# A change to a kernel

A Trainium2 kernel in Tile. Each change is traced through the code before it is run; then its result is given, and at the end why.

## The reference

~~~python
import numpy as np
import jax
import jax.numpy as jnp
def _softmax(x, axis=-1):
    return jax.nn.softmax(x, axis=axis)
def _gelu(x):
    return jax.nn.gelu(x, approximate=True)
def _silu(x):
    return jax.nn.silu(x)
def _sigmoid(x):
    return jax.nn.sigmoid(x)
def _layernorm(x, axis=-1, eps=1e-5):
    m = jnp.mean(x, axis=axis, keepdims=True)
    v = jnp.var(x, axis=axis, keepdims=True)
    return (x - m) / jnp.sqrt(v + eps)
def _scatter_add(tgt, idx, src, axis=0):
    return tgt.at[idx].add(src)
def _segment_sum(src, seg, n):
    return jax.ops.segment_sum(src, seg, n)
kernel_name = 'mk_adj_resnorm_d2_adj_128_096363'
def setup_inputs(seed: int = 0):
    np.random.seed(seed)
    _w = jnp.asarray
    def _rec_inputs():
        import jax
        import jax.numpy as jnp
        _gk = jax.random.key(seed)
        x = -6.503e-05 + 0.07158 * jax.random.normal(jax.random.fold_in(_gk, 1), (2708, 128), jnp.float32)
        _w = (1.0 + jnp.arange(2708, dtype=jnp.float32)) ** -0.5
        _w = _w / _w.mean()
        _pij = jnp.clip(0.0014771 * _w[:, None] * _w[None, :], 0.0, 1.0)
        _a = jax.random.uniform(jax.random.fold_in(_gk, 2), (2708, 2708)) < _pij
        _a = jnp.logical_or(_a, jnp.eye(2708, dtype=bool))
        _af = _a.astype(jnp.float32)
        _af = _af / jnp.maximum(_af.sum(-1, keepdims=True), 1.0)
        adj = _af
        return x, adj
    x, adj = _rec_inputs()
    def _L0_gnn_setup():
        import jax, jax.numpy as jnp
        import numpy as np
        EPS = 1e-05
        MIN_NORM = 1e-15
        def _norm(x):
            return jnp.maximum(jnp.linalg.norm(x, axis=-1, keepdims=True), MIN_NORM)
        def _artanh(x):
            return jnp.arctanh(jnp.clip(x, -1.0 + EPS, 1.0 - EPS))
        def expmap0(u):
            un = _norm(u)
            return jnp.tanh(un) * u / un
        def logmap0(y):
            yn = _norm(y)
            return _artanh(yn) * y / yn
        def mobius_matvec(W, x):
            mx = x @ W
            xn = _norm(x)
            mxn = _norm(mx)
            res = jnp.tanh(mxn / xn * _artanh(xn)) * mx / mxn
            zero = jnp.all(mx == 0.0, axis=-1, keepdims=True)
            return jnp.where(zero, 0.0, res)
        def mobius_scalar_mul(r, x):
            xn = _norm(x)
            return jnp.tanh(r * _artanh(xn)) * x / xn
        def _clamp_abs(x, eps=1e-10):
            return jnp.where(x >= 0.0, jnp.maximum(x, eps), jnp.minimum(x, -eps))
        key = jax.random.key(seed)
        k1, k2, k3 = jax.random.split(key, 3)
        N, D_IN, D_OUT = (8192, 128, 128)
        AVG_DEG = 64.0
        v = 0.1 * jax.random.normal(k1, (N, D_IN), dtype=jnp.float32)
        X = expmap0(v)
        mask = (jax.random.uniform(k2, (N, N)) < AVG_DEG / N).astype(jnp.float32)
        mask = mask + jnp.eye(N, dtype=jnp.float32)
        A_hat = mask / mask.sum(-1, keepdims=True)
        W = jax.random.uniform(k3, (D_IN, D_OUT), dtype=jnp.float32)
        return {'X': X, 'A_hat': A_hat, 'W': W}
    _L0_gnn_all = _L0_gnn_setup()
    _L0_gnn_in = {k: v for k, v in _L0_gnn_all.items() if k in ('W', )}
    del _L0_gnn_all
    def _L1_gnn_setup():
        import jax, jax.numpy as jnp
        import numpy as np
        LN_EPS = 1e-05
        key = jax.random.key(seed)
        ks = jax.random.split(key, 6)
        N, D = (1024, 128)
        return {'node_feats': jax.random.normal(ks[0], (N, D), dtype=jnp.float32), 'adj': jax.random.uniform(ks[1], (N, N), dtype=jnp.float32), 'msg_w': jax.random.normal(ks[2], (D, 2 * D), dtype=jnp.float32) * 0.05, 'msg_b': jax.random.normal(ks[3], (D,), dtype=jnp.float32) * 0.05, 'upd_w': jax.random.normal(ks[4], (D, 2 * D), dtype=jnp.float32) * 0.05, 'upd_b': jax.random.normal(ks[5], (D,), dtype=jnp.float32) * 0.05, 'ln_w': jnp.ones((D,), dtype=jnp.float32), 'ln_b': jnp.zeros((D,), dtype=jnp.float32)}
    _L1_gnn_all = _L1_gnn_setup()
    _L1_gnn_in = {k: v for k, v in _L1_gnn_all.items() if k in ('msg_w', 'msg_b', 'upd_w', 'upd_b', 'ln_w', 'ln_b', )}
    del _L1_gnn_all
    return {
        "x": x,
        "adj": adj,
        "L0_gnn_W": _L0_gnn_in["W"],
        "L1_gnn_msg_w": _L1_gnn_in["msg_w"],
        "L1_gnn_msg_b": _L1_gnn_in["msg_b"],
        "L1_gnn_upd_w": _L1_gnn_in["upd_w"],
        "L1_gnn_upd_b": _L1_gnn_in["upd_b"],
        "L1_gnn_ln_w": _L1_gnn_in["ln_w"],
        "L1_gnn_ln_b": _L1_gnn_in["ln_b"],
    }
def reference(x, adj, L0_gnn_W, L1_gnn_msg_w, L1_gnn_msg_b, L1_gnn_upd_w, L1_gnn_upd_b, L1_gnn_ln_w, L1_gnn_ln_b):
    import jax
    import jax.numpy as jnp
    def _L0_gnn_ref(X, A_hat, W):
        import jax, jax.numpy as jnp
        import numpy as np
        EPS = 1e-05
        MIN_NORM = 1e-15
        def _norm(x):
            return jnp.maximum(jnp.linalg.norm(x, axis=-1, keepdims=True), MIN_NORM)
        def _artanh(x):
            return jnp.arctanh(jnp.clip(x, -1.0 + EPS, 1.0 - EPS))
        def expmap0(u):
            un = _norm(u)
            return jnp.tanh(un) * u / un
        def logmap0(y):
            yn = _norm(y)
            return _artanh(yn) * y / yn
        def mobius_matvec(W, x):
            mx = x @ W
            xn = _norm(x)
            mxn = _norm(mx)
            res = jnp.tanh(mxn / xn * _artanh(xn)) * mx / mxn
            zero = jnp.all(mx == 0.0, axis=-1, keepdims=True)
            return jnp.where(zero, 0.0, res)
        def mobius_scalar_mul(r, x):
            xn = _norm(x)
            return jnp.tanh(r * _artanh(xn)) * x / xn
        def _clamp_abs(x, eps=1e-10):
            return jnp.where(x >= 0.0, jnp.maximum(x, eps), jnp.minimum(x, -eps))
        XW = mobius_matvec(W, X)
        sq = jnp.sum(XW * XW, axis=-1, keepdims=True)
        gamma = 2.0 / jnp.maximum(1.0 - sq, EPS)
        nominator = A_hat @ (gamma * XW)
        denominator = _clamp_abs(A_hat @ (gamma - 1.0))
        two_mean = nominator / denominator
        m = mobius_scalar_mul(0.5, two_mean)
        r = A_hat.sum(-1, keepdims=True)
        AXW = mobius_scalar_mul(r, m)
        return expmap0(jax.nn.relu(logmap0(AXW)))
    def _L1_gnn_ref(node_feats, adj, msg_w, msg_b, upd_w, upd_b, ln_w, ln_b):
        import jax, jax.numpy as jnp
        import numpy as np
        LN_EPS = 1e-05
        D = node_feats.shape[-1]
        s = node_feats @ msg_w[:, :D].T
        d = node_feats @ msg_w[:, D:].T
        messages = jax.nn.gelu(s[:, None, :] + d[None, :, :] + msg_b, approximate=False)
        aggregated = jnp.einsum('ijd,ij->id', messages, adj)
        combined = jnp.concatenate([node_feats, aggregated], axis=-1)
        new_feats = combined @ upd_w.T + upd_b
        h = jax.nn.gelu(new_feats, approximate=False) + node_feats
        mu = jnp.mean(h, axis=-1, keepdims=True)
        var = jnp.var(h, axis=-1, keepdims=True)
        return (h - mu) / jnp.sqrt(var + LN_EPS) * ln_w + ln_b
    x = _layernorm(x + _L0_gnn_ref(x, adj, L0_gnn_W), axis=-1)
    x = _layernorm(x + _L1_gnn_ref(x, adj, L1_gnn_msg_w, L1_gnn_msg_b, L1_gnn_upd_w, L1_gnn_upd_b, L1_gnn_ln_w, L1_gnn_ln_b), axis=-1)
    return x
~~~

## The kernel

This version passes the check below. Parts that the changes do not touch are left out, as marked.

~~~python
from contextlib import ExitStack
import numpy as np
import concourse.bass as bass
import concourse.tile as tile
from concourse import mybir
from concourse.masks import make_identity
from concourse._compat import with_exitstack
F32 = mybir.dt.float32
U32 = mybir.dt.uint32
BF16 = mybir.dt.bfloat16
I32 = mybir.dt.int32
AF = mybir.ActivationFunctionType
OP = mybir.AluOpType
AX = mybir.AxisListType
P = 128
BALL_EPS = 1e-5
MIN_NORM = 1e-15
DEN_EPS = 1e-10
LN_EPS = 1e-5
MAGIC = 1597463007.0
FAR = 6.103033
BREAKS = (11, 18)
CHUNKS = [(0, 16), (16, 22)]
GROUPS = [(0, 8), (8, 6), (14, 4), (18, 2), (20, 2)]
EARLY = 8
SPLIT = 16
RING = 7
def group_of(b):
    if b == 0:
        return [
            [(0, 1, 8), (1, 2, 8)],
            [(2, 4, 8), (4, 6, 4), (6, 8, 4)],
            [(8, 10, 4), (10, 12, 4), (12, 14, 4), (14, 16, 4)],
            [(16, 19, 4), (19, 22, 4)],
        ]
    s = [4, 2, 2, 1] if b == 1 else [2, 1, 1, 1] if b < 9 else [1] * 4
    return [[(0, 4, s[0]), (4, 8, s[1]), (8, 16, s[2]), (16, 22, s[3])]]
TILES = [6, 6, 5, 3, 8, 7, 5, 5, 4, 4, 4, 4, 4, 3, 3, 4, 3, 3, 3, 3, 3, 3, 3, 2, 1]
LATE = [0, 0, 0, 3, 2, 3, 2, 2, 1, 1, 2, 2, 2, 1, 1, 2, 1, 1, 2, 1, 2, 2, 2, 1, 1]
SPAN = 8192.0
def lists():
    out, t, c = [], 0, 0
    for b in range(22):
        for groups in group_of(b):
            n, late = TILES[len(out)], LATE[len(out)]
            wa = 8 * sum(g[2] for g in groups if g[0] < SPLIT)
            wb = 8 * sum(g[2] for g in groups if g[0] >= SPLIT)
            wa, wb = wa + 8 * (wa > 0), wb + 8 * (wb > 0)
            out.append((b, groups, c, wa, wb, t, n, late))
            t += n
            c += wa + wb
    return out, t, c
# ... lines 53 to 63 left out
):
    nc = tc.nc
    N, D = adj.shape[0], P
    assert N % 2 == 0
    NB = (N + P - 1) // P
    NP = NB * P
    rows = [min(P, N - b * P) for b in range(NB)]
    full = NB if rows[-1] == P else NB - 1
    LISTS, NT, NC = lists()
    CMAX = max(v[3] + v[4] for v in LISTS)
    NL = len(LISTS)
    TMAX = max(TILES)
    const = ctx.enter_context(tc.tile_pool(name="const", bufs=1))
    big = ctx.enter_context(tc.tile_pool(name="big", bufs=1))
    sc = ctx.enter_context(tc.tile_pool(name="sc", bufs=1))
    ps = ctx.enter_context(tc.tile_pool(name="ps", bufs=2, space=bass.MemoryType.PSUM))
    pk = const.tile([P, pack.shape[1]], F32, name="pk")
    nc.scalar.dma_start(pk, pack)
    w0_sb, wT, rowvec, o = pk[:, :D], pk[:, D : 5 * D].rearrange("p (i d) -> p i d", d=D), {}, 5 * D
    for name in ("ub", "lw", "lb", "mbr"):
        rowvec[name] = pk[:, o : o + D]
        o += D
    mb, dg = pk[:, o : o + 1], pk[:, o + 1 : o + 1 + NB]
    xT = big.tile([P, NP], F32, name="xT")
    x_sb = big.tile([P, NB, D], F32, name="x_sb")
# ... lines 89 to 92 left out
    ident = const.tile([P, P], F32, name="ident")
    make_identity(nc, ident)
    ones = const.tile([P, P], F32, name="ones")
    nc.gpsimd.memset(ones, 1.0)
    nhalf = const.tile([P, 1], F32, name="nhalf")
    nc.gpsimd.memset(nhalf, -0.5)
    ones_b = const.tile([P, P], BF16, name="ones_b")
    nc.gpsimd.memset(ones_b, 1.0)
    tri = const.tile([P, P], BF16, name="tri")
    nc.gpsimd.affine_select(
        tri, ones_b, pattern=[[1, P]], compare_op=OP.is_gt, fill=0.0, base=0, channel_multiplier=-1
    )
    loose = dict(allow_small_or_imprecise_dtypes=True)
    iota = const.tile([P, TMAX * P], F32, name="iota")
    nc.gpsimd.iota(iota, pattern=[[1, TMAX * P]], base=0, channel_multiplier=0, **loose)
    iotaN = const.tile([P, P], F32, name="iotaN")
    nc.gpsimd.tensor_scalar(iotaN, iota[:, :P], float(N), 1.0, op0=OP.mult, op1=OP.add)
    nc.gpsimd.tensor_scalar_add(iota, iota, 0.5)
    place = const.tile([P, TMAX], F32, name="place")
    nc.gpsimd.iota(place, pattern=[[P, TMAX]], base=1, channel_multiplier=1, **loose)
    nc.gpsimd.tensor_scalar(place, place, SPAN, float(SPLIT * P), op0=OP.mult, op1=OP.add)
    zs = []
    for i in range(2):
        z = const.tile([P, CMAX + 1], F32, name=f"z{i}")
        nc.gpsimd.iota(z[:, 0:1], pattern=[[0, 1]], base=0, channel_multiplier=1, **loose)
        nc.gpsimd.tensor_scalar(z[:, 0:1], z[:, 0:1], float(N), 1.0, op0=OP.mult, op1=OP.add)
        zs.append(z)
    key = const.tile([P, SPLIT], I32, name="key")
    nc.gpsimd.iota(key, pattern=[[-1, SPLIT]], base=127 + 23, channel_multiplier=0)
    nc.vector.tensor_scalar(key, key, 23, None, op0=OP.logical_shift_left)
    kd = const.tile([P, SPLIT, P], BF16, name="kd")
    nc.gpsimd.affine_select(
        kd,
        key.bitcast(F32).unsqueeze(2).to_broadcast([P, SPLIT, P]),
        pattern=[[0, SPLIT], [-1, P]],
        compare_op=OP.is_equal,
        fill=0.0,
        base=0,
        channel_multiplier=1,
    )
    mrow = const.tile([1, 4, P], BF16, name="mrow")
    nc.gpsimd.iota(mrow, pattern=[[0, 4], [-1, P]], base=P, channel_multiplier=0, **loose)
    R = big.tile([P, NT, P], F32, name="R")
    J = const.tile([P, NT], U32, name="J")
    V = const.tile([P, NT], F32, name="V")
    rid = const.tile([P, NT], F32, name="rid")
    top = const.tile([P, NC], F32, name="top")
    limit = const.tile([P, NT], F32, name="limit")
    nc.gpsimd.memset(limit, N - 1.0)
    for _, _, _, wa, wb, t0, n, late in LISTS:
        if n > late:
            nc.gpsimd.memset(limit[:, t0 : t0 + n - late], SPLIT * P - 1.0)
    deg = const.tile([P, NL, 3], F32, name="deg")
    nc.gpsimd.memset(deg, 0.0)
    oe = const.tile([P, NL, 2], F32, name="oe")
    signs = const.tile([P, NB], F32, name="signs")
    poss = const.tile([P, NL], F32, name="poss")
    cap = const.tile([P, NL], F32, name="cap")
    least = const.tile([P, NL], F32, name="least")
    for l, (_, _, _, wa, wb, _, n, late) in enumerate(LISTS):
        nc.gpsimd.memset(cap[:, l : l + 1], float(n * P))
        nc.gpsimd.memset(least[:, l : l + 1], float((n - late) * P if wa and wb else 0))
    of_block = {b: [l for l, v in enumerate(LISTS) if v[0] == b] for b in range(NB)}
    def gather(o, src, at):
        nc.gpsimd.indirect_dma_start(
            out=o, out_offset=None, in_=src, in_offset=bass.IndirectOffsetOnAxis(ap=at, axis=0)
        )
    mx = big.tile([P, NB, D], F32, name="mx")
    y = big.tile([P, NB, D + 2], F32, name="y")
    nom = big.tile([P, NB, D + 2], F32, name="nom")
    def bank(name, bufs=2):
        return ps.tile([P, 512], F32, name=name, bufs=bufs)
    def flat(t):
        return t.rearrange("p b d -> p (b d)")
    def wide(t, n):
        return t.unsqueeze(1).to_broadcast([P, n, D])
    count = [0]
    def cols(n):
        count[0] += 1
        return sc.tile([P, n], F32, name=f"c{count[0]}")
    def rsqrt(v, n, pool=None):
        if pool is None:
            h, t, o = cols(n).bitcast(I32), cols(n), cols(n)
        else:
            h = pool.tile([P, n], I32, name="rh")
            t = pool.tile([P, n], F32, name="rt")
            o = pool.tile([P, n], F32, name="ro")
        nc.vector.tensor_scalar(h, v.bitcast(I32), 1, None, op0=OP.arith_shift_right)
        nc.vector.tensor_scalar(o.bitcast(I32), h, -1.0, MAGIC, op0=OP.mult, op1=OP.add)
        for _ in range(3):
            nc.vector.tensor_mul(t, o, o)
            nc.vector.scalar_tensor_tensor(t, t, -0.5, v, op0=OP.mult, op1=OP.mult)
            nc.vector.scalar_tensor_tensor(o, t, 1.5, o, op0=OP.add, op1=OP.mult)
        return o
    def root(ss, n):
        a, o = cols(n), cols(n)
        nc.vector.tensor_scalar_max(a, ss, MIN_NORM * MIN_NORM)
        q = rsqrt(a, n)
        nc.vector.tensor_mul(o, a, q)
        return o, q
    def artanh(v, n):
# ... lines 194 to 207 left out
        return p
    def touch(func, after):
        nc.scalar.activation(cols(1), after[:, 0:1], func)
    stream = ctx.enter_context(tc.tile_pool(name="stream", bufs=2))
    small = ctx.enter_context(tc.tile_pool(name="small", bufs=2))
    edge = ctx.enter_context(tc.tile_pool(name="edge", bufs=2))
    fin = ctx.enter_context(tc.tile_pool(name="fin", bufs=2))
    ss_x, ss_m = cols(NB), cols(NB)
    touch(AF.Ln, ones)
    quads = [(g, min(4, NB - g)) for g in range(0, NB, 4)]
    for g, n in quads:
        mp = bank("kx")
# ... lines 220 to 222 left out
        setup = nc.scalar.copy(flat(mx[:, g : g + n, :]), mp[:, : n * P])
        t = small.tile([P, 4, D], F32, name="work", bufs=3)
        nc.vector.tensor_mul(t[:, :n, :], mx[:, g : g + n, :], mx[:, g : g + n, :])
        nc.vector.tensor_reduce(ss_m[:, g : g + n], t[:, :n, :], axis=AX.X, op=OP.add)
    for b in range(NB):
        t = small.tile([P, D], F32, name="junk")
        setup = nc.scalar.activation(t, x_sb[:, b, :], AF.Square, accum_out=ss_x[:, b : b + 1])
# ... lines 230 to 246 left out
    nc.vector.memset(y[:, :, D + 1 : D + 2], 1.0)
    nc.vector.tensor_scalar(y[:, :, D], v, 2.0, -1.0, op0=OP.mult, op1=OP.add)
    for g, n in quads:
        nc.vector.tensor_mul(
            y[:, g : g + n, :D], mx[:, g : g + n, :], c[:, g : g + n].unsqueeze(2).to_broadcast([P, n, D])
        )
    ss, ssp = cols(NB), cols(NB)
    def layer0(b):
        aT = stream.tile([P, NB, P], F32, name="aT")
        nc.sync.dma_start(aT, adj_t[b])
        sgn = stream.tile([P, NB, P], BF16, name="sgn", bufs=1)
        nc.scalar.activation(sgn, aT, AF.Sign, accum_out=signs[:, b : b + 1])
        op = bank("mp")
        for j in range(NB):
            if j in BREAKS:
                yield
            nc.tensor.matmul(
                op[:, : D + 2], lhsT=aT[:, j, :], rhs=y[:, j, :], start=(j == 0), stop=(j == NB - 1)
            )
        nc.vector.scalar_tensor_tensor(
            nom[:, b, :], y[:, b, :], dg[:, b : b + 1], op[:, : D + 2], op0=OP.mult, op1=OP.add
        )
        v, t = nom[:, b, :D], small.tile([P, D], F32, name="junk")
        nc.scalar.activation(t, v, AF.Square, accum_out=ss[:, b : b + 1])
        t = small.tile([P, D], F32, name="junk_p", bufs=1)
        nc.vector.scalar_tensor_tensor(
            t, v, 0.0, v, op0=OP.max, op1=OP.mult, accum_out=ssp[:, b : b + 1]
        )
        yield sgn
    def keys(l, sgn):
        b, groups, c0, wa, wb, *_ = LISTS[l]
        w = len(groups) * P
        kp = bank("kx")
        nc.tensor.matmul(
            kp[:, :w], lhsT=ones_b[0:1, :], rhs=mrow.rearrange("p g m -> p (g m)")[:, :w], start=True, stop=False
        )
        for i, (j0, j1, _) in enumerate(groups):
            for j in range(j0, j1):
                q = j if j0 < SPLIT else j - SPLIT + 10
                nc.tensor.matmul(
                    kp[:, i * P : (i + 1) * P], lhsT=sgn[:, j, :], rhs=kd[:, q, :], start=False,
                    stop=(i == len(groups) - 1 and j == j1 - 1),
                )
        c = c0 + 8 * (wa > 0)
        for i, (_, _, S) in enumerate(groups):
            seg = kp[:, i * P : (i + 1) * P].rearrange("p (m s) -> p s m", s=S)
            for s in range(S):
                nc.vector.max(top[:, c : c + 8], seg[:, s, :])
                c += 8
        t = small.tile([P, 4 * P], BF16, name="junk_s", bufs=1)
        nc.scalar.activation(t[:, :w], kp[:, :w], AF.Sign, accum_out=poss[:, l : l + 1])
    EXP = 0x7F800000
    def extract(l):
        b, groups, c0, wa, wb, t0, n, late = LISTS[l]
        C = wa + wb
        def tmp(name, dt=F32, w=CMAX):
            return small.tile([P, w], dt, name=name)[:, :C]
# ... lines 304 to 306 left out
        nc.vector.tensor_scalar(
            lead.bitcast(I32)[:, u0:u1], tk.bitcast(I32)[:, u0:u1], EXP, None, op0=OP.bitwise_and
        )
        nc.vector.tensor_tensor(rest[:, u0:u1], tk[:, u0:u1], lead[:, u0:u1], op=OP.subtract)
        if wa:
            nc.vector.max(tk[:, 0:8], rest[:, 8:wa])
# ... lines 313 to 315 left out
        parts = [(k, s) for k, s in ((0, slice(0, wa)), (1, slice(wa, C))) if s.stop > s.start]
# ... lines 317 to 320 left out
        whole = tmp("whole", I32)
        nc.scalar.copy(whole, tk)
        op = bank("sel", 1)
        db = small.tile([P, 3], BF16, name="db")
# ... lines 325 to 328 left out
        mid = small.tile([P, 2], F32, name="mid")
        nc.vector.scalar_tensor_tensor(mid, op[:, 0:2], -2.0, deg[:, l, 1:3], op0=OP.mult, op1=OP.subtract)
        for k, _ in parts:
            first = n - late if k and wa else 0
            dl = deg[:, l, k + 1 : k + 2]
            for k0 in range(first, n, 4):
                k1 = min(n, k0 + 4)
                r0 = small.tile([P, 4 * P], F32, name="work", bufs=3)[:, : (k1 - k0) * P]
# ... lines 337 to 343 left out
        scan, code = tmp("scan"), tmp("code")
        bits, low = tmp("bits", I32), tmp("low", I32)
        nc.vector.tensor_scalar(
            bits, tk.bitcast(I32), 16, 0x7F80, op0=OP.logical_shift_right, op1=OP.bitwise_and
        )
        nc.vector.tensor_scalar(low, whole, 255, None, op0=OP.bitwise_and)
        for k, s in parts:
            nc.vector.tensor_tensor_scan(scan[:, s], m[:, s], m[:, s], oe[:, l, k : k + 1], op0=OP.add, op1=OP.max)
            nc.vector.scalar_tensor_tensor(
                code[:, s], bits[:, s], 17281.0 + 768 * k, low[:, s], op0=OP.subtract, op1=OP.add
            )
        z = zs[l % 2][:, : C + 1]
        nc.vector.scalar_tensor_tensor(z[:, 1:], scan, SPAN, code, op0=OP.mult, op1=OP.add)
        F = small.tile([P, TMAX], U32, name="F", bufs=3)
        step = 512 // (C + 1)
        for k0 in range(0, n, step):
            k1 = min(n, k0 + step)
            w = k1 - k0
            t = slice(t0 + k0, t0 + k1)
# ... lines 363 to 365 left out
            dist = small.tile([P, 512], F32, name="work", bufs=3)[:, : w * C].rearrange("p (t c) -> p t c", t=w)
# ... lines 367 to 370 left out
            near = small.tile([P, TMAX], F32, name="near")[:, :w]
            nc.vector.tensor_reduce(near, dist, axis=AX.X, op=OP.min, apply_absolute_value=True)
            nc.vector.scalar_tensor_tensor(J[:, t], near, -1.0, limit[:, t], op0=OP.add, op1=OP.min)
            nc.vector.scalar_tensor_tensor(
                F[:, k0:k1], J[:, t], float(b * P * N - 1), rid[:, t], op0=OP.add, op1=OP.add
            )
        for t in range(t0, t0 + n):
            gather(V[:, t : t + 1], adj.rearrange("i (j o) -> (i j) o", o=1), F[:, t - t0 : t - t0 + 1])
    x1, x1T = x_sb, xT
    s_nm = mx
    def layer0_end(b0, b1):
        n = b1 - b0
        sb = slice(b0, b1)
        den, r = nom[:, sb, D], nom[:, sb, D + 1]
        di, t, v, e, f = (cols(n) for _ in range(5))
        nc.vector.tensor_scalar_max(di, den, DEN_EPS)
        nc.vector.tensor_scalar_min(t, den, -DEN_EPS)
# ... lines 388 to 407 left out
        nc.vector.tensor_mul(w, w, t)
        un, uq = root(w, n)
        nc.scalar.activation(f, un, AF.Tanh)
        nc.vector.tensor_mul(f, f, uq)
        nc.vector.tensor_mul(f, f, e)
        if b1 < NB:
            touch(AF.Ln, un)
        yield
        st, mv = sc.tile([P, n, 6], F32, name=f"st{b0}"), sc.tile([P, n, 2], F32, name=f"mv{b0}")
        parts = [(g, min(4, b1 - g)) for g in range(b0, b1, 4)]
        for g, gn in parts:
            tm = nom[:, g : g + gn, :D]
            for k in range(gn):
                nc.scalar.activation(nom[:, g + k, :D], nom[:, g + k, :D], AF.Relu, scale=f[:, g + k - b0 : g + k - b0 + 1])
            nc.vector.tensor_add(tm, tm, x_sb[:, g : g + gn, :])
            for k in range(gn):
# ... lines 424 to 429 left out
        for g, gn in parts:
# ... lines 431 to 438 left out
            dt = edge.tile([P, 4, D], F32, name="dt", bufs=1)
            for k0 in range(0, gn, 2):
                n2 = min(2, gn - k0)
                sd = bank("X")
                for k in range(n2):
                    i = slice((g + k0 + k) * P, (g + k0 + k + 1) * P)
                    nc.tensor.matmul(
                        sd[:, 2 * k * D : 2 * (k + 1) * D], lhsT=x1T[:, i], rhs=flat(wT[:, 0:2, :]), start=True, stop=True
                    )
                sd = sd.rearrange("p (b h d) -> p h b d", h=2, d=D)[:, :, :n2, :]
                last["ACT"] = nc.scalar.copy(dt[:, k0 : k0 + n2, :], sd[:, 1])
                i = slice(g + k0, g + k0 + n2)
                nc.vector.tensor_add(s_nm[:, i, :], sd[:, 0], wide(rowvec["mbr"], n2))
            nc.sync.dma_start(
                table[g * P : (g + gn) * P, :].rearrange("(b p) d -> p b d", p=P), dt[:, :gn, :]
            )
            last["DVE"] = nc.vector.tensor_add(nom[:, g : g + gn, :D], s_nm[:, g : g + gn, :], dt[:, :gn, :])
    last = {}
    ends, found, placed = [], [], []
    with tc.issue_after(setup.ins):
        for b in range(NB):
            work = layer0(b)
            next(work)
            for x in placed:
                next(x, None)
            placed = []
            next(work)
            for x in found:
                next(x)
            placed, found = found, []
            sgn = next(work)
            for l in of_block[b]:
                keys(l, sgn)
                found.append(extract(l))
            if b == 0 or b == NB - 1:
                for x in found:
                    next(x)
                    next(x, None)
                for x in placed:
                    next(x, None)
                found, placed = [], []
            for e in ends:
                next(e, None)
            for b0, b1 in CHUNKS:
                if b == b1 - 1 and b1 < NB:
                    ends.append(layer0_end(b0, b1))
                    next(ends[-1])
    for e in ends:
        for _ in e:
            pass
    with tc.high_priority():
        for _ in layer0_end(*CHUNKS[-1]):
            pass
    gd = nom
    for ins in last.values():
        ctx.enter_context(tc.issue_after(ins.ins))
    for g, n in quads:
        nc.scalar.activation(gd[:, g : g + n, :D], gd[:, g : g + n, :D], AF.Gelu)
        for k in range(n):
            nc.scalar.mul(gd[:, g + k, :D], gd[:, g + k, :D], dg[:, g + k : g + k + 1])
    xlb = y
    for g, n in quads:
        nc.vector.tensor_add(xlb[:, g : g + n, :D], x1[:, g : g + n, :], wide(rowvec["lb"], n))
    def moments(v, st, mv, ks, k0=0):
        for k in ks:
            nc.vector.bn_stats(st[:, k - k0, :], v[:, k, :])
            nc.vector.bn_aggr(mv[:, k, :], st[:, k - k0, :])
    def inverse_root(ve, n, pool, last):
        if not last:
            return rsqrt(ve, n, pool)
        o = pool.tile([P, n], F32, name="ro")
        nc.gpsimd.tensor_tensor(o, ve, nhalf[:, 0:1].to_broadcast([P, n]), op=OP.pow)
        return o
    def update(h, k, b, ags):
        up = bank("sel", 1)
        s = slice(b * P, (b + 1) * P)
        nc.tensor.matmul(up[:, :D], lhsT=x1T[:, s], rhs=wT[:, 2, :], start=True, stop=False)
        for ag in ags:
            nc.tensor.matmul(up[:, :D], lhsT=ag, rhs=wT[:, 3, :], start=False, stop=False)
        nc.tensor.matmul(up[:, :D], lhsT=ones[0:1, :], rhs=rowvec["ub"][0:1, :], start=False, stop=True)
        nc.scalar.activation(h[:, k, :], up[:, :D], AF.Gelu)
    def finish(h, b0, n, pool, last):
        mv = mvs.pop(b0)
        ve = pool.tile([P, n], F32, name="ve1")
# ... lines 523 to 525 left out
        st = pool.tile([P, n, 6], F32, name="st1")
        mw = pool.tile([P, n, 2], F32, name="mv1")
# ... lines 528 to 534 left out
        ve = pool.tile([P, n], F32, name="ve1")
# ... lines 536 to 538 left out
        if not last:
            nb = pool.tile([P, n], F32, name="nb")
# ... lines 541 to 550 left out
    def first(h, b0, n, pool, k):
        if k == 0:
            mvs[b0] = pool.tile([P, n, 2], F32, name="mv0")
        st = pool.tile([P, 1, 6], F32, name="st0")
        nc.vector.tensor_add(h[:, k, :], h[:, k, :], x1[:, b0 + k, :])
        moments(h, st, mvs[b0], [k], k)
    def node(h, k, b, b0, n, ag, more, pool):
        agT = edge.tile([P, P], F32, name="agT")
        nc.scalar.copy(agT, ag[:, :P])
        yield
        update(h, k, b, [agT, *more])
        yield
        first(h, b0, n, pool, k)
        if k == n - 1:
            yield
            yield from finish(h, b0, n, pool, last=(b == NB - 1))
    queue = []
    def step():
        for g in list(queue):
            if next(g, queue) is queue:
                queue.remove(g)
    def ring(w):
        return edge.tile([P, 4, P], F32, name="dd", bufs=RING)[:, :w, :]
    def messages(b, ag, tiles, first, final, bins, room=ring):
        for q, k0 in enumerate(range(0, len(tiles), 4)):
            ts = tiles[k0 : k0 + 4]
            w = len(ts)
            dd = room(w)
            X = bank(bins[q % len(bins)]).rearrange("p (t d) -> p t d", d=D)[:, :w, :]
            rv = edge.tile([P, 4, P], F32, name="rv", bufs=3)
            for k, t in enumerate(ts):
                gather(dd[:, k, :], table[: SPLIT * P] if t in soon else table, J[:, t : t + 1])
                nc.tensor.matmul(X[:, k, :], lhsT=R[:, t, :], rhs=s_nm[:, b, :], start=True, stop=True)
                nc.vector.tensor_scalar(
                    rv[:, k, :], iotaN, rid[:, t : t + 1], V[:, t : t + 1], op0=OP.is_equal, op1=OP.mult
                )
            nc.vector.tensor_tensor(dd, X, dd, op=OP.add)
            nc.scalar.activation(dd, dd, AF.Gelu)
            for k in range(w):
                nc.tensor.matmul(
                    ag[:, :P],
                    lhsT=dd[:, k, :],
                    rhs=rv[:, k, :],
                    start=(first and k0 == 0 and k == 0),
                    stop=(final and k0 + k == len(tiles) - 1),
                )
            step()
    def own(b, ag):
        nc.tensor.matmul(ag[:, :P], lhsT=gd[:, b, :D], rhs=ident, start=True, stop=False)
    early, late, soon = {}, {}, set()
    for b in range(NB):
        spans = [(t0, t0 + n - lt, t0 + n) for l in of_block[b] for *_, t0, n, lt in [LISTS[l]]]
        early[b] = [t for a, e, _ in spans for t in range(a, e)]
        late[b] = [t for _, e, z in spans for t in range(e, z)]
        soon.update(early[b])
    slab, quads_in = stream.tile([P, NB, P], F32, name="aT"), [0, 0]
    def roomy(w):
        quads_in[0] += 1
        if quads_in[0] <= RING:
            return ring(w)
        quads_in[1] += w
        return slab[:, quads_in[1] - w : quads_in[1], :]
    for b in range(EARLY):
        ag = bank("ag", 1)
        own(b, ag)
        messages(b, ag, early[b], False, True, ["X"], roomy)
        nc.scalar.copy(gd[:, b, :D], ag[:, :P])
    for g0, gn in GROUPS:
        h = gd[:, g0 : g0 + gn, :D]
        for b in range(g0, g0 + gn):
            ag = bank("mp")
            if b < EARLY:
                messages(b, ag, late[b], True, True, ["X", "kx"])
            else:
                own(b, ag)
                messages(b, ag, early[b] + late[b], False, True, ["X", "kx"])
            queue.append(node(h, b - g0, b, g0, gn, ag, [gd[:, b, :D]] if b < EARLY else [], fin))
    while queue:
        step()
    bad = sc.tile([P, NL], F32, name="bad")
    nc.vector.tensor_add(bad, oe[:, :, 1], deg[:, :, 2])
    nc.vector.tensor_tensor(bad, bad, cap, op=OP.is_gt)
    low_ = sc.tile([P, NL], F32, name="low_")
# ... lines 634 to 643 left out
        for c0, _, wa, wb, k in runs
        for s in ([slice(0, 8)] if wa else []) + ([slice(wa + wb - 8, wa + wb)] if wb else [])
    ]
    bad1 = sc.tile([P, len(seconds) + 2], F32, name="bad1")
    for i, v in enumerate(seconds):
        k = v.shape[1]
        f = small.tile([P, NL, 8], F32, name="bits3")[:, :k, :]
        nc.vector.tensor_scalar(f.bitcast(I32), v.bitcast(I32), EXP, None, op0=OP.bitwise_and)
# ... lines 652 to 658 left out
    flags = sc.tile([P, 2], F32, name="flags")
# ... lines 660 to 664 left out
    cnt = sc.tile([P, 2], F32, name="cnt")
# ... lines 666 to 670 left out
    tot = sc.tile([P, 4], F32, name="tot")
# ... lines 672 to 675 left out
    flag = sc.tile([P, 1], I32, name="flag")
    nc.vector.tensor_copy(flag, tot[:, 0:1])
    dense = nc.values_load(flag[0:1, 0:1], min_val=0, max_val=2 * P + 1)
    with tc.If(dense > 0):
        with tc.tile_pool(name="dn", bufs=1) as dn:
            room = R.rearrange("p t i -> p (t i)")
            dT, sT, agT, row = (room[:, k * NP : (k + 1) * NP] for k in range(4))
            ge = flat(mx)
            nc.vector.memset(agT, 0.0)
            for c0 in range(0, NP, 512):
                c1_ = min(NP, c0 + 512)
                dp = bank("mp")
                nc.tensor.matmul(dp[:, : c1_ - c0], lhsT=wT[:, 1, :], rhs=x1T[:, c0:c1_], start=True, stop=True)
                nc.vector.tensor_copy(dT[:, c0:c1_], dp[:, : c1_ - c0])
                sp = bank("kx")
                nc.tensor.matmul(sp[:, : c1_ - c0], lhsT=wT[:, 0, :], rhs=x1T[:, c0:c1_], start=True, stop=True)
                nc.vector.tensor_scalar_add(sT[:, c0:c1_], sp[:, : c1_ - c0], mb)
            with tc.For_i(0, N, 1) as i:
                nc.sync.dma_start(row[:, :N], adj[bass.ds(i, 1), :].to_broadcast([P, N]))
                nc.scalar.activation(ge[:, :N], dT[:, :N], AF.Gelu, bias=sT[:, bass.ds(i, 1)])
                nc.vector.tensor_mul(ge[:, :N], ge[:, :N], row[:, :N])
                nc.vector.tensor_reduce(agT[:, bass.ds(i, 1)], ge[:, :N], axis=AX.X, op=OP.add)
            for b in range(NB):
                h = dn.tile([P, 1, D], F32, name="h")
# ... lines 700 to 703 left out
_INS = [
# ... lines 705 to 714 left out
def by_partition(a, w):
    n = a.shape[0]
    nb = (n + P - 1) // P
    whole = np.zeros((nb * P, w), a.dtype)
    whole[:n] = a.reshape(n, w)
    return whole.reshape(nb, P, w).transpose(1, 0, 2).reshape(P, nb * w)
# ... lines 721 to 723 left out
    whole = np.zeros((nb * P, nb * P), adj.dtype)
# ... lines 725 to 729 left out
    parts = [w0] + [w[:, h * P : (h + 1) * P].T for w in (msg_w, upd_w) for h in (0, 1)]
# ... lines 731 to 738 left out
def kernel(**inputs):
# ... lines 740 to 746 left out
    def put(name, a):
        a = _np.ascontiguousarray(a)
        arrays[f"in_{name}_dram"] = a
        return nc.dram_tensor(f"in_{name}_dram", a.shape, _mybir.dt.from_np(a.dtype), kind="ExternalInput").ap()
# ... lines 751 to 754 left out
    table = nc.dram_tensor("table_dram", (-(-shape[0] // P) * P, P), F32, kind="Internal").ap()
    out = nc.dram_tensor("out_0_dram", shape, _mybir.dt.from_np(_np.dtype("float32")), kind="ExternalOutput").ap()
# ... lines 757 to 767 left out
~~~

## The check

Each version is built for the chip and then run in the instruction-level simulator with its race detector on. The run must end, and the outputs must be finite and agree with the reference within bounds. A version can fail by a data race, a semaphore race, a deadlock, NaN or inf, wrong values, a read of memory that it has not written, or a refusal by the build. The simulator fills memory that was never written with NaN and refuses most reads of bytes that still belong to an earlier tile. Tile gives a tile its slot at its first write; tiles of one tag take their slots in the order in which the code first writes them, while other ready work may be reordered; a deadlock over slots is found when the kernel is built.

## Change 1, to the kernel above

~~~diff
--- before.py
+++ after.py
@@ -20,10 +20,11 @@
 MAGIC = 1597463007.0
 FAR = 6.103033
 BREAKS = (11, 18)
-CHUNKS = [(0, 16), (16, 22)]
+CHUNKS = [(0, 10), (10, 17), (17, 22)]
 GROUPS = [(0, 8), (8, 6), (14, 4), (18, 2), (20, 2)]
 EARLY = 8
-SPLIT = 16
+FETCH = 14
+SPLIT, BITS = 10, 16
 RING = 7
 def group_of(b):
     if b == 0:
@@ -34,9 +35,9 @@
             [(16, 19, 4), (19, 22, 4)],
         ]
     s = [4, 2, 2, 1] if b == 1 else [2, 1, 1, 1] if b < 9 else [1] * 4
-    return [[(0, 4, s[0]), (4, 8, s[1]), (8, 16, s[2]), (16, 22, s[3])]]
+    return [[(0, 4, s[0]), (4, 10, s[1]), (10, 16, s[2]), (16, 22, s[3])]]
 TILES = [6, 6, 5, 3, 8, 7, 5, 5, 4, 4, 4, 4, 4, 3, 3, 4, 3, 3, 3, 3, 3, 3, 3, 2, 1]
-LATE = [0, 0, 0, 3, 2, 3, 2, 2, 1, 1, 2, 2, 2, 1, 1, 2, 1, 1, 2, 1, 2, 2, 2, 1, 1]
+LATE = [0, 0, 4, 3, 3, 3, 2, 2, 2, 2, 2, 2, 2, 1, 2, 2, 2, 2, 2, 2, 2, 2, 2, 1, 1]
 SPAN = 8192.0
 def lists():
     out, t, c = [], 0, 0
@@ -110,21 +111,21 @@
     nc.gpsimd.tensor_scalar_add(iota, iota, 0.5)
     place = const.tile([P, TMAX], F32, name="place")
     nc.gpsimd.iota(place, pattern=[[P, TMAX]], base=1, channel_multiplier=1, **loose)
-    nc.gpsimd.tensor_scalar(place, place, SPAN, float(SPLIT * P), op0=OP.mult, op1=OP.add)
+    nc.gpsimd.tensor_scalar(place, place, SPAN, float(BITS * P), op0=OP.mult, op1=OP.add)
     zs = []
     for i in range(2):
         z = const.tile([P, CMAX + 1], F32, name=f"z{i}")
         nc.gpsimd.iota(z[:, 0:1], pattern=[[0, 1]], base=0, channel_multiplier=1, **loose)
         nc.gpsimd.tensor_scalar(z[:, 0:1], z[:, 0:1], float(N), 1.0, op0=OP.mult, op1=OP.add)
         zs.append(z)
-    key = const.tile([P, SPLIT], I32, name="key")
-    nc.gpsimd.iota(key, pattern=[[-1, SPLIT]], base=127 + 23, channel_multiplier=0)
+    key = const.tile([P, BITS], I32, name="key")
+    nc.gpsimd.iota(key, pattern=[[-1, BITS]], base=127 + 23, channel_multiplier=0)
     nc.vector.tensor_scalar(key, key, 23, None, op0=OP.logical_shift_left)
-    kd = const.tile([P, SPLIT, P], BF16, name="kd")
+    kd = const.tile([P, BITS, P], BF16, name="kd")
     nc.gpsimd.affine_select(
         kd,
-        key.bitcast(F32).unsqueeze(2).to_broadcast([P, SPLIT, P]),
-        pattern=[[0, SPLIT], [-1, P]],
+        key.bitcast(F32).unsqueeze(2).to_broadcast([P, BITS, P]),
+        pattern=[[0, BITS], [-1, P]],
         compare_op=OP.is_equal,
         fill=0.0,
         base=0,
@@ -169,7 +170,7 @@
     count = [0]
     def cols(n):
         count[0] += 1
-        return sc.tile([P, n], F32, name=f"c{count[0]}")
+        return sc.tile([P, NB], F32, name=f"c{count[0]}")[:, :n]
     def rsqrt(v, n, pool=None):
         if pool is None:
             h, t, o = cols(n).bitcast(I32), cols(n), cols(n)
@@ -250,19 +251,21 @@
         nc.vector.tensor_mul(
             y[:, g : g + n, :D], mx[:, g : g + n, :], c[:, g : g + n].unsqueeze(2).to_broadcast([P, n, D])
         )
-    ss, ssp = cols(NB), cols(NB)
+    ss, ssp = (sc.tile([P, NB], F32, name=name) for name in ("ss", "ssp"))
+    products = []
     def layer0(b):
         aT = stream.tile([P, NB, P], F32, name="aT")
         nc.sync.dma_start(aT, adj_t[b])
         sgn = stream.tile([P, NB, P], BF16, name="sgn", bufs=1)
         nc.scalar.activation(sgn, aT, AF.Sign, accum_out=signs[:, b : b + 1])
-        op = bank("mp")
+        op = bank("mp", 3)
         for j in range(NB):
             if j in BREAKS:
                 yield
-            nc.tensor.matmul(
+            p = nc.tensor.matmul(
                 op[:, : D + 2], lhsT=aT[:, j, :], rhs=y[:, j, :], start=(j == 0), stop=(j == NB - 1)
             )
+        products.append(p)
         nc.vector.scalar_tensor_tensor(
             nom[:, b, :], y[:, b, :], dg[:, b : b + 1], op[:, : D + 2], op0=OP.mult, op1=OP.add
         )
@@ -282,7 +285,7 @@
         )
         for i, (j0, j1, _) in enumerate(groups):
             for j in range(j0, j1):
-                q = j if j0 < SPLIT else j - SPLIT + 10
+                q = j if j0 < SPLIT else j - NB + BITS
                 nc.tensor.matmul(
                     kp[:, i * P : (i + 1) * P], lhsT=sgn[:, j, :], rhs=kd[:, q, :], start=False,
                     stop=(i == len(groups) - 1 and j == j1 - 1),
@@ -300,7 +303,7 @@
         b, groups, c0, wa, wb, t0, n, late = LISTS[l]
         C = wa + wb
         def tmp(name, dt=F32, w=CMAX):
-            return small.tile([P, w], dt, name=name)[:, :C]
+            return small.tile([P, w], dt, name=name, bufs=2 if name in ("m", "whole") else 1)[:, :C]
         tk = top[:, c0 : c0 + C]
         u0, u1 = 8 * (wa > 0), C - 8 * (wb > 0)
         lead, rest = tmp("lead"), tmp("rest")
@@ -350,7 +353,7 @@
         for k, s in parts:
             nc.vector.tensor_tensor_scan(scan[:, s], m[:, s], m[:, s], oe[:, l, k : k + 1], op0=OP.add, op1=OP.max)
             nc.vector.scalar_tensor_tensor(
-                code[:, s], bits[:, s], 17281.0 + 768 * k, low[:, s], op0=OP.subtract, op1=OP.add
+                code[:, s], bits[:, s], 17281.0 + P * (NB - BITS) * k, low[:, s], op0=OP.subtract, op1=OP.add
             )
         z = zs[l % 2][:, : C + 1]
         nc.vector.scalar_tensor_tensor(z[:, 1:], scan, SPAN, code, op0=OP.mult, op1=OP.add)
@@ -376,11 +379,14 @@
             )
         for t in range(t0, t0 + n):
             gather(V[:, t : t + 1], adj.rearrange("i (j o) -> (i j) o", o=1), F[:, t - t0 : t - t0 + 1])
-    x1, x1T = x_sb, xT
+    x1, x1T, gd = x_sb, xT, nom
     s_nm = mx
     def layer0_end(b0, b1):
         n = b1 - b0
         sb = slice(b0, b1)
+        count[0] = 0
+        if b1 < NB:
+            touch(AF.Ln, nom[:, b0, :])
         den, r = nom[:, sb, D], nom[:, sb, D + 1]
         di, t, v, e, f = (cols(n) for _ in range(5))
         nc.vector.tensor_scalar_max(di, den, DEN_EPS)
@@ -410,8 +416,6 @@
         nc.scalar.activation(f, un, AF.Tanh)
         nc.vector.tensor_mul(f, f, uq)
         nc.vector.tensor_mul(f, f, e)
-        if b1 < NB:
-            touch(AF.Ln, un)
         yield
         st, mv = sc.tile([P, n, 6], F32, name=f"st{b0}"), sc.tile([P, n, 2], F32, name=f"mv{b0}")
         parts = [(g, min(4, b1 - g)) for g in range(b0, b1, 4)]
@@ -446,59 +450,18 @@
                         sd[:, 2 * k * D : 2 * (k + 1) * D], lhsT=x1T[:, i], rhs=flat(wT[:, 0:2, :]), start=True, stop=True
                     )
                 sd = sd.rearrange("p (b h d) -> p h b d", h=2, d=D)[:, :, :n2, :]
-                last["ACT"] = nc.scalar.copy(dt[:, k0 : k0 + n2, :], sd[:, 1])
+                nc.scalar.copy(dt[:, k0 : k0 + n2, :], sd[:, 1])
                 i = slice(g + k0, g + k0 + n2)
                 nc.vector.tensor_add(s_nm[:, i, :], sd[:, 0], wide(rowvec["mbr"], n2))
             nc.sync.dma_start(
                 table[g * P : (g + gn) * P, :].rearrange("(b p) d -> p b d", p=P), dt[:, :gn, :]
             )
-            last["DVE"] = nc.vector.tensor_add(nom[:, g : g + gn, :D], s_nm[:, g : g + gn, :], dt[:, :gn, :])
-    last = {}
-    ends, found, placed = [], [], []
-    with tc.issue_after(setup.ins):
-        for b in range(NB):
-            work = layer0(b)
-            next(work)
-            for x in placed:
-                next(x, None)
-            placed = []
-            next(work)
-            for x in found:
-                next(x)
-            placed, found = found, []
-            sgn = next(work)
-            for l in of_block[b]:
-                keys(l, sgn)
-                found.append(extract(l))
-            if b == 0 or b == NB - 1:
-                for x in found:
-                    next(x)
-                    next(x, None)
-                for x in placed:
-                    next(x, None)
-                found, placed = [], []
-            for e in ends:
-                next(e, None)
-            for b0, b1 in CHUNKS:
-                if b == b1 - 1 and b1 < NB:
-                    ends.append(layer0_end(b0, b1))
-                    next(ends[-1])
-    for e in ends:
-        for _ in e:
-            pass
-    with tc.high_priority():
-        for _ in layer0_end(*CHUNKS[-1]):
-            pass
-    gd = nom
-    for ins in last.values():
-        ctx.enter_context(tc.issue_after(ins.ins))
-    for g, n in quads:
-        nc.scalar.activation(gd[:, g : g + n, :D], gd[:, g : g + n, :D], AF.Gelu)
-        for k in range(n):
-            nc.scalar.mul(gd[:, g + k, :D], gd[:, g + k, :D], dg[:, g + k : g + k + 1])
+            nc.vector.tensor_add(gd[:, g : g + gn, :D], s_nm[:, g : g + gn, :], dt[:, :gn, :])
+            nc.scalar.activation(gd[:, g : g + gn, :D], gd[:, g : g + gn, :D], AF.Gelu)
+            for k in range(g, g + gn):
+                nc.scalar.mul(gd[:, k, :D], gd[:, k, :D], dg[:, k : k + 1])
+            yield
     xlb = y
-    for g, n in quads:
-        nc.vector.tensor_add(xlb[:, g : g + n, :D], x1[:, g : g + n, :], wide(rowvec["lb"], n))
     def moments(v, st, mv, ks, k0=0):
         for k in ks:
             nc.vector.bn_stats(st[:, k - k0, :], v[:, k, :])
@@ -554,9 +517,9 @@
         st = pool.tile([P, 1, 6], F32, name="st0")
         nc.vector.tensor_add(h[:, k, :], h[:, k, :], x1[:, b0 + k, :])
         moments(h, st, mvs[b0], [k], k)
-    def node(h, k, b, b0, n, ag, more, pool):
+    def node(h, k, b, b0, n, more, pool=fin):
         agT = edge.tile([P, P], F32, name="agT")
-        nc.scalar.copy(agT, ag[:, :P])
+        nc.scalar.copy(agT, sums.pop(b)[:, :P])
         yield
         update(h, k, b, [agT, *more])
         yield
@@ -569,32 +532,6 @@
         for g in list(queue):
             if next(g, queue) is queue:
                 queue.remove(g)
-    def ring(w):
-        return edge.tile([P, 4, P], F32, name="dd", bufs=RING)[:, :w, :]
-    def messages(b, ag, tiles, first, final, bins, room=ring):
-        for q, k0 in enumerate(range(0, len(tiles), 4)):
-            ts = tiles[k0 : k0 + 4]
-            w = len(ts)
-            dd = room(w)
-            X = bank(bins[q % len(bins)]).rearrange("p (t d) -> p t d", d=D)[:, :w, :]
-            rv = edge.tile([P, 4, P], F32, name="rv", bufs=3)
-            for k, t in enumerate(ts):
-                gather(dd[:, k, :], table[: SPLIT * P] if t in soon else table, J[:, t : t + 1])
-                nc.tensor.matmul(X[:, k, :], lhsT=R[:, t, :], rhs=s_nm[:, b, :], start=True, stop=True)
-                nc.vector.tensor_scalar(
-                    rv[:, k, :], iotaN, rid[:, t : t + 1], V[:, t : t + 1], op0=OP.is_equal, op1=OP.mult
-                )
-            nc.vector.tensor_tensor(dd, X, dd, op=OP.add)
-            nc.scalar.activation(dd, dd, AF.Gelu)
-            for k in range(w):
-                nc.tensor.matmul(
-                    ag[:, :P],
-                    lhsT=dd[:, k, :],
-                    rhs=rv[:, k, :],
-                    start=(first and k0 == 0 and k == 0),
-                    stop=(final and k0 + k == len(tiles) - 1),
-                )
-            step()
     def own(b, ag):
         nc.tensor.matmul(ag[:, :P], lhsT=gd[:, b, :D], rhs=ident, start=True, stop=False)
     early, late, soon = {}, {}, set()
@@ -603,28 +540,96 @@
         early[b] = [t for a, e, _ in spans for t in range(a, e)]
         late[b] = [t for _, e, z in spans for t in range(e, z)]
         soon.update(early[b])
-    slab, quads_in = stream.tile([P, NB, P], F32, name="aT"), [0, 0]
-    def roomy(w):
-        quads_in[0] += 1
-        if quads_in[0] <= RING:
-            return ring(w)
-        quads_in[1] += w
-        return slab[:, quads_in[1] - w : quads_in[1], :]
-    for b in range(EARLY):
-        ag = bank("ag", 1)
-        own(b, ag)
-        messages(b, ag, early[b], False, True, ["X"], roomy)
-        nc.scalar.copy(gd[:, b, :D], ag[:, :P])
-    for g0, gn in GROUPS:
-        h = gd[:, g0 : g0 + gn, :D]
-        for b in range(g0, g0 + gn):
-            ag = bank("mp")
-            if b < EARLY:
-                messages(b, ag, late[b], True, True, ["X", "kx"])
-            else:
-                own(b, ag)
-                messages(b, ag, early[b] + late[b], False, True, ["X", "kx"])
-            queue.append(node(h, b - g0, b, g0, gn, ag, [gd[:, b, :D]] if b < EARLY else [], fin))
+    def fours(parts, before):
+        v = [(b, t, t == ts[0], t == ts[-1], before) for b, ts in parts for t in ts]
+        return [v[k : k + 4] for k in range(0, len(v), 4)]
+    work = fours([(b, early[b]) for b in range(EARLY)], True)
+    ahead = len(work)
+    work += fours([(b, late[b] if b < EARLY else early[b] + late[b]) for b in range(NB)], False)
+    rooms, sums = [], {}
+    done = [0]
+    group = {b: (g0, gn) for g0, gn in GROUPS for b in range(g0, g0 + gn)}
+    def fetch():
+        if len(rooms) < len(work):
+            dd = edge.tile([P, 4, P], F32, name="dd", bufs=RING)
+            for k, (_, t, *_) in enumerate(work[len(rooms)]):
+                gather(dd[:, k, :], table[: SPLIT * P] if t in soon else table, J[:, t : t + 1])
+            rooms.append(dd)
+    def messages():
+        q, ts = done[0], work[done[0]]
+        done[0] += 1
+        w = len(ts)
+        dd = rooms[q][:, :w, :]
+        X = bank("kx" if q >= ahead and q % 2 else "X").rearrange("p (t d) -> p t d", d=D)[:, :w, :]
+        rv = edge.tile([P, 4, P], F32, name="rv", bufs=3)
+        for k, (b, t, *_) in enumerate(ts):
+            nc.tensor.matmul(X[:, k, :], lhsT=R[:, t, :], rhs=s_nm[:, b, :], start=True, stop=True)
+            nc.vector.tensor_scalar(
+                rv[:, k, :], iotaN, rid[:, t : t + 1], V[:, t : t + 1], op0=OP.is_equal, op1=OP.mult
+            )
+        nc.vector.tensor_tensor(dd, X, dd, op=OP.add)
+        nc.scalar.activation(dd, dd, AF.Gelu)
+        for k, (b, t, first, final, before) in enumerate(ts):
+            mine = before or b >= EARLY
+            if first:
+                while len(sums) > 2:
+                    step()
+                sums[b] = bank("mp", 3)
+                if mine:
+                    own(b, sums[b])
+            nc.tensor.matmul(
+                sums[b][:, :P], lhsT=dd[:, k, :], rhs=rv[:, k, :], start=(first and not mine), stop=final
+            )
+            if final and before:
+                nc.scalar.copy(gd[:, b, :D], sums.pop(b)[:, :P])
+            elif final:
+                g0, gn = group[b]
+                queue.append(node(gd[:, g0 : g0 + gn, :D], b - g0, b, g0, gn, [gd[:, b, :D]] if b < EARLY else []))
+        fetch()
+        step()
+    ends, found, placed = [], [], []
+    with tc.issue_after(setup.ins):
+        for b in range(NB):
+            block = layer0(b)
+            next(block)
+            for x in placed:
+                next(x, None)
+            placed = []
+            next(block)
+            for x in found:
+                next(x)
+            placed, found = found, []
+            sgn = next(block)
+            for l in of_block[b]:
+                keys(l, sgn)
+                found.append(extract(l))
+            if b == 0 or b == NB - 1:
+                for x in found:
+                    next(x)
+                    next(x, None)
+                for x in placed:
+                    next(x, None)
+                found, placed = [], []
+            for e in ends:
+                next(e, None)
+                next(e, None)
+            if b >= FETCH:
+                fetch()
+            for b0, b1 in CHUNKS:
+                if b == b1 - 1 and b1 < NB:
+                    ends.append(layer0_end(b0, b1))
+                    next(ends[-1])
+    for e in ends:
+        for _ in e:
+            pass
+    for _ in layer0_end(*CHUNKS[-1]):
+        with tc.issue_after(products[-1].ins):
+            for _ in range(2):
+                messages()
+    for g, n in quads:
+        nc.vector.tensor_add(xlb[:, g : g + n, :D], x1[:, g : g + n, :], wide(rowvec["lb"], n))
+    while done[0] < len(work):
+        messages()
     while queue:
         step()
     bad = sc.tile([P, NL], F32, name="bad")
@@ -684,7 +689,7 @@
             nc.vector.memset(agT, 0.0)
             for c0 in range(0, NP, 512):
                 c1_ = min(NP, c0 + 512)
-                dp = bank("mp")
+                dp = bank("mp", 3)
                 nc.tensor.matmul(dp[:, : c1_ - c0], lhsT=wT[:, 1, :], rhs=x1T[:, c0:c1_], start=True, stop=True)
                 nc.vector.tensor_copy(dT[:, c0:c1_], dp[:, : c1_ - c0])
                 sp = bank("kx")
~~~

### Trace

1. The hunks in order:
- Constants: `CHUNKS` has three parts, `SPLIT` becomes 10, and `BITS` is 16. Group edges and `LATE` move.
- `place`, `key` and `kd` take `BITS`.
- `cols` makes `[P, NB]` tiles and slices them.
- `ss` and `ssp` get their own names. `products` is a new list, and "mp" goes to 3 banks.
- `q` and the code offset use `NB - BITS`. `tmp` uses 1 slot except for `m` and `whole`.
- `layer0_end` resets `count`, touches Ln on `nom`, and now computes and scales `gd` with a yield per part.
- `node` takes its bank from `sums`.
- `messages` becomes quads from `work`, with `fetch` filling tag "dd". The main loop moves below these definitions and calls `fetch` from b=14.
- The dense path uses `bank("mp", 3)`.

2. PSUM space. Before: kx 2, mp 2, X 2, sel 1, ag 1 = 8. After: kx 2, mp 3, X 2, sel 1 = 8. "ag" has no printed user left. The banks fit.

3. Key encoding. For j≥10, `q = j - NB + BITS` runs from 4 (j=10) to 15 (j=21), inside `kd`'s 16 entries. The decoding offset is 128·6 = 768, the old constant. A group such as (8, 10) has q 8, 9 and (10, 12) has q 4, 5. The encoding is consistent.

4. Width. List 2 of block 0 now straddles the split: wa = 8·4+8 = 40, wb = 8·12+8 = 104, C = 144. Then `step = 512 // 145` = 3 and 3·144 = 432 fits the 512-wide "work" tile. `CMAX` comes from `LISTS`, so the other tiles follow it.

5. Reuse of the `cols` names. Could chunk (10, 17), started at b=16, take the slot of chunk 0's `f` while it is still to be read? Chunk 0 starts at b=9. Its `f` is last read in the Relu loop after the first printed yield. Two `next` calls per block from b=10 to b=16 give 14 resumes before the reset at b=16. The three parts (0,4), (4,4), (8,2) need few of them. `ss` and `ssp` no longer draw on `cols`. No conflict appears in the printed lines; artanh's and part of layer0_end's are left out.

6. The Ln touch. `touch` runs `nc.scalar.activation(cols(1), after[:, 0:1], func)`. The old operands were `ones` and `un`, and `un` comes from `root`, which is positive. The new call is `touch(AF.Ln, nom[:, b0, :])`, so the operand is feature 0 of the nominator for 128 nodes. `nom` is `y·dg + op`, and `y` is `mx` times a factor. `mx = x @ W`, with x centred on zero, has both signs. Relu reaches `nom` only after the yield. Some of the 128 values are therefore negative, and Ln of them is NaN. It is written to a scratch column that no printed line reads. This happens for b0=0 and b0=10 on every schedule. It counts as NaN on the way, though it does not itself reach an output.

7. Early fetches. At b=14 the gather takes `table[: SPLIT * P]`, rows 0..1279. Chunk 0's resumes at b=10..14 number ten before that fetch, against a first yield and three part yields in print. The printed yields put those table writes earlier in the trace. J of blocks 0..7 is traced by about b=9. These reads are ordered after their writers.

8. How far do fetches run ahead? Early tiles: block 0 gives 6+6+1+0 = 13, then 5, 4, 3, 3, 2, 2, 2, for 34 in all. That is 9 quads, so `ahead` = 9 and q=0..8 are early. Blocks 14..21 call `fetch` eight times, so q=0..7 are held. "dd" has 7 slots, so q=7 waits for quad 0's release, which comes from `messages` traced later. Quad 0 needs only J, V, R, `s_nm` and its own gather, none of them from q=7, so that wait can end.

9. The last chunk. `layer0_end(17, 22)` yields first after the tanh lines, before any table write of blocks 17..21. The body then calls `messages()` twice, and each ends in `fetch()`. These trace q=8 (early) and q=9. q=9 is the first late quad of block 0, the four late tiles of list 2, gathered from the whole `table`. Its real columns lie in blocks 8..15, already written. Its spare slots may be clipped by `limit` to N-1 = 2707, but part of extract is left out, so that alone is not leaned on.

10. Second trip. After part (17, 4) the next two fetches are at latest q=10 and q=11. q=10 holds list 3's three late tiles of block 0, which cover `(16, 19)` and `(19, 22)`. Block 21's rows 2688..2707 are written only by part (21, 1), traced afterwards. Block 0's normalised weights total about 557 and those twenty columns about 10. Times 0.0014771, about 8 edges are expected. These gathers read DRAM rows not yet written. Further yields in the omitted lines would only move the fetches earlier.

11. Do the dependencies mend step 10? The gather precedes the write in the trace, so tracking makes the write wait for the read, not the reverse. The access is ordered, hence no race, but it reads the NaN fill of `table`. The old code traced every `layer0_end` before any message.

12. Could that ordering deadlock? q=11's gather waits for quad 4's slot, and the table write of part (21, 1) waits for that gather. Quad 4 needs an "X" bank after an `sd`, which is freed by the `dt` copy and the `s_nm` add, not by the table DMA. No cycle shows. `while len(sums) > 2: step()` also ends, because `node` pops `sums` on its first step.

13. Weighing. Two faults hold on every schedule: Ln of negative `nom` values, met first, and gathers of block 21's table rows before their writer. The second might instead be reported as a read of unwritten memory. The forecast is NaN, first from the Ln touch and otherwise from the gathers.

Verdict before the run: it produces NaN or inf (chance of passing: 5 in 100).

### Result

The version produced NaN or inf.

~~~text
NonfiniteError: dt.float32@nom_198_set:[[2860, 128], [1, 1]]_acted has 57 nan elements, 44.53125%
~~~

## Trying a fix

Step 6 found it: row step 2860 is 22·130, one `nom` column over 128 partitions, and 57 of 128 is 44.53125%. Ln needs a positive operand from the same tile: column `D + 1`, the row sum. Steps 9 and 10's late gathers must wait for the last table writes.

~~~diff
--- before.py
+++ after.py
@@ -387,5 +387,5 @@
         count[0] = 0
         if b1 < NB:
-            touch(AF.Ln, nom[:, b0, :])
+            touch(AF.Ln, nom[:, b0, D + 1 :])
         den, r = nom[:, sb, D], nom[:, sb, D + 1]
         di, t, v, e, f = (cols(n) for _ in range(5))
@@ -547,9 +547,9 @@
     ahead = len(work)
     work += fours([(b, late[b] if b < EARLY else early[b] + late[b]) for b in range(NB)], False)
-    rooms, sums = [], {}
+    rooms, sums, written = [], {}, []
     done = [0]
     group = {b: (g0, gn) for g0, gn in GROUPS for b in range(g0, g0 + gn)}
     def fetch():
-        if len(rooms) < len(work):
+        if len(rooms) < (len(work) if written else ahead):
             dd = edge.tile([P, 4, P], F32, name="dd", bufs=RING)
             for k, (_, t, *_) in enumerate(work[len(rooms)]):
@@ -626,5 +626,9 @@
         with tc.issue_after(products[-1].ins):
             for _ in range(2):
-                messages()
+                if done[0] < ahead:
+                    messages()
+    written.append(True)
+    for _ in range(done[0] + RING - len(rooms)):
+        fetch()
     for g, n in quads:
         nc.vector.tensor_add(xlb[:, g : g + n, :D], x1[:, g : g + n, :], wide(rowvec["lb"], n))
~~~

Adjacency rows are normalised, so Ln reads about 1. Only the nine early quads can be fetched before the last chunk ends; late ones then follow every table write, and refilling to 7 rooms matches the 7 slots of "dd". No tile is added. Remaining risks are left-out yields that put early gathers ahead of chunk 0's writes, and the new `LATE` counts, hidden until now. They weigh moderately. Chance of passing: 77 in 100.

The patched version passed the check.

The pass confirms that the signed Ln operand was the reported fault and that the gated schedule runs; the patched version was not run on a chip. The patch cures the operand and still waits on `nom`. No run tested the `fetch` gate alone. "Steps 9 and 10's late gathers must wait" rests on the printed yields for q=10 and q=11, with edges into block 21 counted, as an expectation, for q=10 alone; for q=9 it rests on left-out `extract` lines. Given up, by the printed yields: the fetches of q=9 to q=11 ahead of the last table write, and those of q=12 and q=13 in the loop after it.

## Why change 1 failed

The rule that decides the case is the check's demand for finite values, which covers an activation's scratch result too; the signs come from the code. The earlier kernel was protected because it touched `un`, a root with a positive floor. No printed line reads the result, so on a chip this NaN alone would reach no output. The gathers ahead of block 21's rows would matter there; before the change every `layer0_end` was traced before any message.

The trace in hindsight. Step 6 decided it. Recounted and holding: C = 144, 34 early tiles, 9 quads, fetches up to q=7 in the block loop, q=8 and q=9 after the first yield, and q=10 and q=11 after part (17, 4), by the printed yields.

One number is false. Step 10 has "normalised weights total about 557"; the sum over block 0 is about 560. Its estimate of about 8 edges stands. Step 8's "needs only" is too short a list: quad 0 also needs `rid`, `gd[:, 0]` through `own`, and banks of "X" and "mp". None of these comes from q=7, so its conclusion stands.

The failing run settles step 6. It did not test steps 9 to 11, and the patched version, which passed, gates the late fetches of steps 9 and 10 away, so it shows neither fault nor safety there. Steps 5, 9 and 10 leaned partly on left-out lines and said so.

To carry over. When a dummy activation that warms a table gets a new operand, check that every value of that operand lies in the function's domain, even if its result is thrown away. When gathers move ahead of a table's writers, check which rows are already written at each fetch.
